# Adaptive-norm transformer block with causal attention and grouped mixture of experts

A Trainium2 kernel in Tile, and a series of changes to it. Each change is traced through the code, then its result is given.

The kernel walks 16 chunks of 512 tokens (two sequences of 256), with eight head pairs per chunk, in a software pipeline of 128 steps plus a short tail. In each step TensorE forms key-by-query scores in PSUM banks, VectorE adds `mask` and takes the row minimum of the negated scores, ScalarE takes the exponential with row sums, and the scaled values are summed two steps later. Portions of the norms, the routing and the row scatter are dealt into fixed places of the steps through `table`. Routed rows go to DRAM with indirect DMAs, and the expert phase then runs over lists of 512 rows using the same PSUM pools. Tile derives the semaphores from the accesses to each tile, and a tile takes its slot at its first write, after the earlier tile in that slot has been released.

## The inputs

The reference program's inputs, by name, type and shape:

~~~text
L0_attn_x: float32 [32, 256, 128]
L0_attn_W_qkv: float32 [3072, 128]
L0_attn_b_qkv: float32 [3072]
L0_attn_W_o: float32 [128, 1024]
L0_attn_b_o: float32 [128]
L0_ffn_gate_weight: float32 [32, 128]
L0_ffn_gate_bias: float32 [32]
L0_ffn_w_gate: float32 [32, 128, 64]
L0_ffn_w_up: float32 [32, 128, 64]
L0_ffn_w_down: float32 [32, 64, 128]
L0_ffn_shared_w_gate: float32 [128, 64]
L0_ffn_shared_w_up: float32 [128, 64]
L0_ffn_shared_w_down: float32 [64, 128]
L0_ffn_anchor_w_gate: float32 [16, 128, 32]
L0_ffn_anchor_w_up: float32 [16, 128, 32]
L0_ffn_anchor_w_down: float32 [16, 32, 128]
L0_c: float32 [32, 128]
L0_wmod: float32 [128, 768]
~~~

## The kernel

This version passes the check below. Parts that the changes do not touch are left out, as marked.

~~~python
from contextlib import ExitStack
import concourse.bass as bass
import concourse.tile as tile
from concourse import mybir
from concourse._compat import with_exitstack
from concourse.masks import make_identity
F32 = mybir.dt.float32
U32 = mybir.dt.uint32
AF = mybir.ActivationFunctionType
ALU = mybir.AluOpType
AX = mybir.AxisListType
PSUM = bass.MemoryType.PSUM
DRAM = bass.MemoryType.DRAM
P = 128
B, S, D = 32, 256, 128
H, DH = 16, 64
E, EI = 32, 64
NG = 4
EPG = E // NG
TOPK = 6
L, LI = 16, 32
SI = 64
CH = 512
NT = CH // P
BPC = CH // S
BLK = 32
NCH = B * S // CH
NP = H // 2
NE = E * EI // P
NA = L * LI // P
LN_EPS = 1e-5
RMS_EPS = 1.1920929e-07
BIG = 1e30
FILL = 2e30
MARK = 3e30
LISTS = 2 * B * S // CH + NG - 1
EARLY = 6
FIRST = 2 * (EARLY + 1) - (NG - 1)
LEVELS = (6, 8, 10, 12, 14, 15)
SPAN = B * S + CH
GW = EPG + L // NG + 1
OWN = 16
ROW = D + (NG - 1) * GW + OWN
NOWHERE = 4.0 * B * S
MAXT = B * S // CH
# ... lines 46 to 69 left out
):
# ... lines 71 to 74 left out
    const = ctx.enter_context(tc.tile_pool(name="const", bufs=1))
    wpool = ctx.enter_context(tc.tile_pool(name="weights", bufs=1))
    keep = ctx.enter_context(tc.tile_pool(name="keep", bufs=1))
    dram = ctx.enter_context(tc.tile_pool(name="scratch", bufs=1, space=DRAM))
    xin = ctx.enter_context(tc.tile_pool(name="xin", bufs=4))
    nin = ctx.enter_context(tc.tile_pool(name="nin", bufs=1))
    ln = ctx.enter_context(tc.tile_pool(name="ln", bufs=1))
    small = ctx.enter_context(tc.tile_pool(name="small", bufs=2))
    rt = ctx.enter_context(tc.tile_pool(name="route", bufs=1))
    rowp = ctx.enter_context(tc.tile_pool(name="rows", bufs=3))
    until_experts = ctx.enter_context(ExitStack())
    early = until_experts.enter_context(tc.tile_pool(name="early", bufs=1))
    def load(name, shape, src, eng, pool=early):
        t = pool.tile(shape, F32, tag=name, name=name)
        eng.dma_start(out=t, in_=src)
        return t
    ct_sb = load("ct_sb", [P, B], c_t, nc.sync)
    x0 = xin.tile([P, NT, D], F32, tag="xt", name="xt_0")
    nc.sync.dma_start(out=x0, in_=x_v[0])
    wmod_sb = early.tile([P, 6 * D], F32, tag="wmod_sb", name="wmod_sb")
    nc.sync.dma_start(out=wmod_sb[:, 0 : 2 * D], in_=wmod[:, 0 : 2 * D])
    bqk_sb = load("bqk_sb", [P, 2, NP], b_qk.rearrange("c p t -> p c t"), nc.scalar)
    wqkv_sb = early.tile([P, 3, H * DH], F32, tag="wqkv_sb", name="wqkv_sb")
    def load_qkv(c0, c1, f0, f1, eng):
        eng.dma_start(
            out=wqkv_sb[:, c0:c1, f0:f1],
            in_=w_qkv[c0:c1, :, f0:f1].rearrange("c m f -> m c f"),
        )
# ... lines 103 to 111 left out
    x1_in = xin.tile([P, NT, D], F32, tag="xt", name="xt_1")
    nc.sync.dma_start(out=x1_in, in_=x_v[1])
    gb_sb = load("gb_sb", [P, E], gate_b.partition_broadcast(P), nc.sync, wpool)
    wd_sb = wpool.tile([P, NE, D], F32, tag="wd_sb", name="wd_sb")
    ad_sb = wpool.tile([P, NA, D], F32, tag="ad_sb", name="ad_sb")
    sg_sb = wpool.tile([P, SI], F32, tag="sg_sb", name="sg_sb")
    su_sb = wpool.tile([P, SI], F32, tag="su_sb", name="su_sb")
    sd_sb = wpool.tile([P, D], F32, tag="sd_sb", name="sd_sb")
# ... lines 120 to 134 left out
    ident = const.tile([P, P], F32, tag="ident", name="ident")
    make_identity(nc, ident)
    mask = const.tile([P, 3, P], F32, tag="mask", name="mask")
    nc.gpsimd.memset(mask, 0.0)
    for blk, rows, base in ((0, slice(0, P), 0), (2, slice(0, DH), -DH), (2, slice(DH, P), 0)):
        nc.gpsimd.affine_select(
            out=mask[rows, blk, :],
            in_=mask[rows, blk, :],
            compare_op=ALU.is_ge,
            fill=BIG,
            base=base,
            pattern=[[1, P]],
            channel_multiplier=-1,
        )
    mask = mask.rearrange("p a b -> p (a b)")
    before = const.tile([P, NG, NG], F32, tag="before", name="before")
    nc.gpsimd.memset(before, 0.0)
    for g in range(1, NG):
        nc.gpsimd.memset(before[:, g, 0:g], 1.0)
    mhalf = const.tile([P, NT], F32, tag="mhalf", name="mhalf")
    nc.gpsimd.memset(mhalf, -0.5)
    behind = const.tile([P, P], F32, tag="behind", name="behind")
    nc.gpsimd.memset(behind, 0.0)
    nc.gpsimd.affine_select(
        out=behind, in_=behind, compare_op=ALU.is_ge, fill=1.0, base=0,
        pattern=[[-1, P]], channel_multiplier=1,
    )
    ones = const.tile([P, P], F32, tag="ones", name="ones")
    nc.gpsimd.memset(ones, 1.0)
    first = const.tile([P, 1], F32, tag="first", name="first")
    nc.gpsimd.memset(first, 0.0)
    nc.gpsimd.memset(first[0:1], 1.0)
    row_of = const.tile([P, NT], F32, tag="row_of", name="row_of")
    nc.gpsimd.iota(
        row_of, pattern=[[1, NT]], base=B * S, channel_multiplier=NT,
        allow_small_or_imprecise_dtypes=True,
    )
    tile_no = const.tile([P, LISTS, 1], F32, tag="tile_no", name="tile_no")
# ... lines 173 to 176 left out
    fulls = const.tile([P, 1, MAXT + 1], F32, tag="fulls", name="fulls")
    nc.gpsimd.iota(
        fulls, pattern=[[0, 1], [CH, MAXT + 1]], base=0, channel_multiplier=0,
        allow_small_or_imprecise_dtypes=True,
    )
    origin = const.tile([P, NG], F32, tag="origin", name="origin")
    nc.gpsimd.iota(
        origin, pattern=[[SPAN, NG]], base=0, channel_multiplier=0,
        allow_small_or_imprecise_dtypes=True,
    )
    rows_d = dram.tile([NG * SPAN + CH, ROW], F32, tag="rows_d", name="rows_d")
    blank = early.tile([P, NT, ROW], F32, tag="blank", name="blank")
# ... lines 189 to 191 left out
    BLANKS = (NG * SPAN + CH) // CH
    def write_blank(i):
        nc.sync.dma_start(
            out=rows_d[i * CH : (i + 1) * CH].rearrange("(p i) f -> p i f", i=NT), in_=blank
        )
    negbq = const.tile([P, NP], F32, tag="negbq", name="negbq")
    mod_dram = dram.tile([B, 6, D], F32, tag="mod_dram", name="mod_dram")
    gate_dram = dram.tile([B, D], F32, tag="gate_dram", name="gate_dram")
    nt_pool = until_experts.enter_context(tc.tile_pool(name="n_t", bufs=2))
    n_0 = nt_pool.tile([P, CH], F32, tag="n_t", name="n_t_0")
    ps_sc = ctx.enter_context(tc.tile_pool(name="ps_sc", bufs=1, space=PSUM))
    turns = [0]
    def score_bank(name, shape=(P, CH)):
        turns[0] += 1
        return ps_sc.tile(list(shape), F32, tag=f"sc{turns[0] % 4}", name=name)
    score_banks = [[score_bank(f"psc_{b}_{h}") for h in range(2)] for b in range(BPC)]
    for b in range(BPC):
        for h in range(2):
            nc.vector.memset(score_banks[b][h], 0.0)
    with tc.tile_pool(name="mod", bufs=1) as mp, tc.tile_pool(
        name="mod_ps", bufs=1, space=PSUM
    ) as mps:
        TPB = NT // BPC
        silb = mp.tile([P, BPC, P], F32, tag="silb", name="silb")
        nc.scalar.activation(silb, ct_sb[:, 0:BPC].unsqueeze(2).to_broadcast([P, BPC, P]), AF.Silu)
        sil = mp.tile([P, B], F32, tag="sil", name="sil")
        nc.scalar.activation(sil, ct_sb, AF.Silu)
        ex0 = mp.tile([P, 1], F32, tag="ex0", name="ex0")
        nc.scalar.activation(ex0, first, AF.Exp)
        pmb = mps.tile([P, BPC, 2, D], F32, tag="pmb", name="pmb")
        for b in range(BPC):
            nc.tensor.matmul(
                pmb[:, b].rearrange("p j d -> p (j d)"), silb[:, b, :], wmod_sb[:, 0 : 2 * D],
                start=True, stop=True,
            )
        pm = mps.tile([B, 2, 4, D], F32, tag="pm", name="pm")
        for n in range(2):
            nc.tensor.matmul(
                pm[:, n, 0:3].rearrange("b j d -> b (j d)"), sil,
                wmod_sb[:, 3 * n * D : 3 * (n + 1) * D], start=True, stop=True,
            )
        st0 = mp.tile([P, NT, 6], F32, tag="st0", name="st0")
        mv0 = mp.tile([P, NT, 2], F32, tag="mv0", name="mv0")
# ... lines 235 to 238 left out
        r0, nm0, ss0, rr0 = (
            mp.tile([P, NT], F32, tag=k, name=k) for k in ("r0", "nm0", "ss0", "rr0")
# ... lines 241 to 244 left out
        h0 = mp.tile([P, NT, D], F32, tag="h0", name="h0")
        pt0 = mps.tile([P, CH], F32, tag="pt0", name="pt0")
        for b in range(BPC):
# ... lines 248 to 258 left out
            for i in range(NT)[part]:
                sq0 = mp.tile([P, D], F32, tag="sq0", name=f"sq0_{i}")
# ... lines 261 to 263 left out
        mod = mp.tile([B, 7, D], F32, tag="mod", name="mod_sb")
        nc.vector.tensor_copy(mod[:, 0:3:2, :], pm[:, :, 0, :])
        nc.vector.tensor_scalar_add(mod[:, 1:4:2, :], pm[:, :, 1, :], 1.0)
        g, sgn = (mp.tile([B, 2, D], F32, tag=k, name=k) for k in ("g", "sgn"))
# ... lines 268 to 277 left out
        for i in range(NT):
            nc.vector.tensor_scalar_mul(h0[:, i, :], h0[:, i, :], rr0[:, i : i + 1])
            nc.tensor.transpose(pt0[:, i * P : (i + 1) * P], h0[:, i, :], ident)
        nc.scalar.copy(n_0, pt0)
        nc.vector.tensor_scalar_mul(negbq, bqk_sb[:, 0, :], -1.0)
    x1_all, h2_all = [], []
    for c in range(NCH):
        x1_all.append(keep.tile([P, NT, D], F32, tag=f"x1_{c}", name=f"x1_{c}"))
        h2_all.append(keep.tile([P, CH], F32, tag=f"h2_{c}", name=f"h2_{c}"))
    NS = NCH * NP
    LAG = 2
    HALF = NP // 2
    kept = const.tile([P, len(LEVELS), NG], F32, tag="kept", name="kept")
    with ExitStack() as actx:
        qk = until_experts.enter_context(tc.tile_pool(name="qk", bufs=3))
        vp = until_experts.enter_context(tc.tile_pool(name="v", bufs=2))
        st = until_experts.enter_context(tc.tile_pool(name="st", bufs=LAG + 2))
        vsp = until_experts.enter_context(tc.tile_pool(name="vs", bufs=2))
        zp = until_experts.enter_context(tc.tile_pool(name="z", bufs=2))
        hdp = actx.enter_context(tc.tile_pool(name="hd", bufs=2, space=DRAM))
        sp = until_experts.enter_context(tc.tile_pool(name="s", bufs=4 * (LAG + 1)))
        ps_mm = actx.enter_context(tc.tile_pool(name="ps_mm", bufs=2, space=PSUM))
        ps_av = actx.enter_context(tc.tile_pool(name="ps_av", bufs=1, space=PSUM))
        ps_wo = actx.enter_context(tc.tile_pool(name="ps_wo", bufs=1, space=PSUM))
        chunk = [{} for _ in range(NCH)]
# ... lines 303 to 305 left out
        def by_batch(row):
            return row.unsqueeze(2).to_broadcast([P, BPC, TPB, D])
        def tokens(t):
            return t.rearrange("p (b i) d -> p b i d", b=BPC)
        def rsqrt(src, eps, name):
            e = small.tile([P, NT], F32, tag="rs_in", name=f"{name}_in")
            nc.gpsimd.tensor_scalar_add(e, src, eps)
            r = small.tile([P, NT], F32, tag="rs_out", name=f"{name}_out")
            nc.gpsimd.tensor_tensor(r, e, mhalf, ALU.pow)
            return r
        def moments(src, name):
            stats = small.tile([P, NT, 6], F32, tag="stats", name=f"{name}_stats")
            for i in range(NT):
                nc.vector.bn_stats(stats[:, i, :], src[:, i, :])
            return stats
        def aggregate(stats, name):
            mv = small.tile([P, NT, 2], F32, tag="mv", name=f"{name}_mv")
            for i in range(NT):
                nc.vector.bn_aggr(mv[:, i, :], stats[:, i, :])
            return mv
        def normalized(src, mv, name):
            r = rsqrt(mv[:, :, 1], LN_EPS, name)
            nm = small.tile([P, NT], F32, tag="nm", name=f"{name}_nm")
            nc.gpsimd.tensor_tensor(nm, mv[:, :, 0], r, ALU.mult)
            nc.gpsimd.tensor_scalar_mul(nm, nm, -1.0)
            xh = ln.tile([P, NT, D], F32, tag=f"xh{name[:3]}", name=f"{name}_xh")
# ... lines 332 to 337 left out
        def modulated(dst, h, mb):
            for out_, op, j in ((h, ALU.mult, 1), (dst, ALU.add, 0)):
                for b in range(BPC):
                    part = slice(b * TPB, (b + 1) * TPB)
                    nc.gpsimd.tensor_tensor(
                        out_[:, part, :], h[:, part, :],
                        mb[:, b, j, :].unsqueeze(1).to_broadcast([P, TPB, D]), op,
                    )
        def load_blocks(dst, rows):
            return [
                nc.sync.dma_start(
                    out=dst[b * BLK : (b + 1) * BLK],
                    in_=rows[:, b * BLK : (b + 1) * BLK].rearrange("(x c) r -> c x r", c=BLK),
                )
                for b in range(P // BLK)
            ]
        def through_dram(src, tag, name):
            hd = hdp.tile([CH, D], F32, tag="hd", name=f"hd_{name}")
            nc.sync.dma_start(out=hd.rearrange("(i p) d -> p i d", p=P), in_=src)
            hb = ln.tile([P, CH // BLK, BLK], F32, tag=tag, name=f"hb_{name}")
            load_blocks(hb, hd)
            return hb.rearrange("p x r -> p (x r)")
        def batch_rows(c, first_row, tag):
            mb = nin.tile([P, BPC, 2, D], F32, tag=tag, name=f"{tag}_{c}")
            nc.sync.dma_start(
                out=mb,
                in_=mod_dram[c * BPC : (c + 1) * BPC, first_row : first_row + 2]
                .partition_broadcast(P),
            )
            return mb
        def load_x(c):
            xt = xin.tile([P, NT, D], F32, tag="xt", name=f"xt_{c}")
            nc.sync.dma_start(out=xt, in_=x_v[c])
            chunk[c].update(x=xt)
        def load_mod1(c):
            chunk[c]["mb"] = batch_rows(c, 0, "mb")
        def norm1_moments(c):
            chunk[c]["st1"] = moments(chunk[c]["x"], f"ln1_{c}")
        def norm1_aggregate(c):
            chunk[c]["mv1"] = aggregate(chunk[c].pop("st1"), f"ln1_{c}")
        def norm1_normalize(c):
            chunk[c]["h"] = normalized(chunk[c]["x"], chunk[c].pop("mv1"), f"ln1_{c}")
        def norm1_modulate(c):
            modulated(chunk[c]["h"], chunk[c]["h"], chunk[c].pop("mb"))
        def norm1_squares(c, half):
            if half == 0:
                chunk[c]["ss"] = small.tile([P, NT], F32, tag="ss", name=f"ss_{c}")
            for i in range(half * NT // 2, (half + 1) * NT // 2):
                sq = ln.tile([P, D], F32, tag="sq", name=f"sq_{c}_{i}")
                nc.scalar.activation(
                    sq, chunk[c]["h"][:, i, :], AF.Square, accum_out=chunk[c]["ss"][:, i : i + 1]
                )
        def norm1_scale(c):
            h = chunk[c]["h"]
            ms = small.tile([P, NT], F32, tag="ms", name=f"ms_{c}")
            nc.gpsimd.tensor_scalar_mul(ms, chunk[c].pop("ss"), 1.0 / D)
            r = rsqrt(ms, RMS_EPS, f"rms_{c}")
            for i in range(NT):
                nc.gpsimd.tensor_scalar_mul(h[:, i, :], h[:, i, :], r[:, i : i + 1])
        def norm1_turn(c):
            n_t = nt_pool.tile([P, CH], F32, tag="n_t", name=f"n_t_{c}")
            nc.vector.transpose(n_t, chunk[c].pop("hb"))
            chunk[c]["n"] = n_t
        def norm1_send(c):
            chunk[c]["hb"] = through_dram(chunk[c].pop("h"), "xhln1", f"ln1_{c}")
        def in_halves(ps, a, b, start=True, stop=True, exchanged=False):
            for h in range(2):
                r = slice(h * DH, (h + 1) * DH)
                to = slice((1 - h) * DH, (2 - h) * DH) if exchanged else r
                nc.tensor.matmul(ps[to], a[:, r], b, start=start, stop=stop)
        def values(h2, i):
            c, j = divmod(h2, 2)
            if i == 0:
                step_of["v", h2] = vp.tile([P, NT, CH], F32, tag="vt", name=f"v_{c}_{j}")
            pv = ps_mm.tile([P, CH], F32, tag="mm", name=f"pv_{c}_{j}_{i}")
            in_halves(
                pv, chunk[c]["n"][:, i * P : (i + 1) * P], wqkv_sb[:, 2, j * CH : (j + 1) * CH],
                exchanged=i % 2 == 1,
            )
            return lambda: nc.vector.tensor_add(
                step_of["v", h2][:, i, :], pv, bv_sb[:, j * CH : (j + 1) * CH]
            )
        def query_product(s):
            c, t = divmod(s, NP)
            pq = ps_mm.tile([P, CH], F32, tag="mm", name=f"pq_{s}")
            in_halves(pq, wqkv_sb[:, 0, t * P : (t + 1) * P], chunk[c]["n"])
            q = qk.tile([P, CH], F32, tag="q", name=f"q_{s}")
            step_of["q", s] = q
            return lambda: nc.vector.tensor_scalar(
                q, pq, -1.0, negbq[:, t : t + 1], ALU.mult, ALU.add
            )
        def key_product(s):
            c, t = divmod(s, NP)
            pk = ps_mm.tile([P, CH], F32, tag="mm", name=f"pk_{s}")
            in_halves(pk, wqkv_sb[:, 1, t * P : (t + 1) * P], chunk[c]["n"])
            k = qk.tile([P, CH], F32, tag="k", name=f"k_{s}")
            step_of["k", s] = k
            return lambda: nc.scalar.activation(
                k, pk, AF.Identity, bias=bqk_sb[:, 1, t : t + 1]
            )
        def score_products(s):
            q, k = step_of.pop(("q", s)), step_of.pop(("k", s))
            ps = []
            for b in range(BPC):
                o = b * S
                pb = score_banks[b]
                for n in range(S // DH):
                    half = (0, 1, 1, 0)[n]
                    for h in range(2):
                        r = slice(h * DH, (h + 1) * DH)
                        nc.tensor.matmul(
                            pb[h][
                                half * DH : (half + 1) * DH,
                                n // 2 * P + n * DH : n // 2 * P + S,
                            ],
                            k[r, o + n * DH : o + (n + 1) * DH],
                            q[r, o + n * DH : o + S],
                            start=True,
                            stop=True,
                        )
                ps.append(pb)
            step_of["ps", s] = ps
            step_of["spare"] = ps[1][1][:, 3 * P :]
            step_of["e", s] = [[None, None] for _ in range(BPC)]
            step_of["mn", s] = st.tile([P, BPC, 2, 2], F32, tag="mn", name=f"mn_{s}")
            step_of["sm", s] = st.tile([P, BPC, 2, 2], F32, tag="sm", name=f"sm_{s}")
        def lowest(s, b, h):
            ps, mn = step_of["ps", s][b][h], step_of["mn", s]
            e = sp.tile([P, 3 * P], F32, tag="e", name=f"e_{s}_{b}_{h}")
            step_of["e", s][b][h] = e
            for kb in range(2):
                cols = slice(0, 2 * P) if kb == 0 else slice(2 * P, 3 * P)
                nc.vector.tensor_tensor_reduce(
                    e[:, cols], ps[:, cols], mask[:, cols], 1.0, 3e38,
                    ALU.add, ALU.min, mn[:, b, kb, h : h + 1],
                )
        def exponential(s, b, h):
            e, mn, sm = step_of["e", s][b][h], step_of["mn", s], step_of["sm", s]
            for kb in range(2):
                cols = slice(0, 2 * P) if kb == 0 else slice(2 * P, 3 * P)
                nc.scalar.activation(
                    e[:, cols], e[:, cols], AF.Exp, bias=mn[:, b, kb, h : h + 1], scale=-1.0,
                    accum_out=sm[:, b, kb, h : h + 1],
                )
        def inverse_sums(s):
            sm = step_of.pop(("sm", s))
            rc = st.tile([P, BPC, 2, 2], F32, tag="rc", name=f"rc_{s}")
            nc.vector.reciprocal(
                rc.rearrange("p b k h -> p (b k h)"), sm.rearrange("p b k h -> p (b k h)")
            )
            step_of["rc", s] = rc
        def scaled_values(s):
            c, t = divmod(s, NP)
            vt, rc = step_of["v", s // HALF], step_of.pop(("rc", s))
            vs = vsp.tile([P, BPC * 2, 2, DH], F32, tag="vs", name=f"vs_{s}")
# ... lines 493 to 503 left out
        def weighted_sums(s):
            vs, es = step_of.pop(("vs", s)), step_of.pop(("e", s))
            pav = ps_av.tile([P, CH], F32, tag="av", name=f"pav_{s}")
# ... lines 507 to 519 left out
        def heads_out(s):
            z = zp.tile([P, CH], F32, tag="z", name=f"z_{s}")
            nc.scalar.copy(z, step_of.pop(("pav", s)))
            step_of["z", s] = z
        def project(s):
            c, t = divmod(s, NP)
            if t == 0:
                chunk[c]["po"] = ps_wo.tile([P, NT, D], F32, tag="po", name=f"po_{c}")
# ... lines 528 to 533 left out
        def load_mods(c):
            chunk[c]["mg"] = batch_rows(c, 4, "mg")
            chunk[c]["mb2"] = batch_rows(c, 2, "mb2")
        def rest_bias(c):
            x = tokens(chunk[c]["x"])
            for b in range(BPC):
                nc.gpsimd.tensor_tensor(
                    x[:, b], x[:, b], by_batch(chunk[c]["mg"][:, :, 1, :])[:, b], ALU.add
                )
        def rest_gate(c):
            o_t = ln.tile([P, NT, D], F32, tag="o_t", name=f"o_t_{c}")
            mg = chunk[c].pop("mg")
            for b in range(BPC):
                nc.vector.tensor_tensor(
                    tokens(o_t)[:, b], tokens(chunk[c]["po"])[:, b],
                    by_batch(mg[:, :, 0, :])[:, b], ALU.mult,
                )
            chunk[c]["o_t"] = o_t
        def rest_sum(c):
            nc.vector.tensor_add(x1_all[c], chunk[c].pop("x"), chunk[c].pop("o_t"))
        def norm2_moments(c):
            chunk[c]["st2"] = moments(x1_all[c], f"ln2_{c}")
        def norm2_aggregate(c):
            chunk[c]["mv2"] = aggregate(chunk[c].pop("st2"), f"ln2_{c}")
        def norm2_normalize(c):
            chunk[c]["xh"] = normalized(x1_all[c], chunk[c].pop("mv2"), f"ln2_{c}")
        def norm2_modulate(c):
            rows = rowp.tile([P, NT, ROW], F32, tag="rows", name=f"rows_{c}")
            nc.gpsimd.memset(rows[:, :, D + NG * GW :], 0.0)
            modulated(rows[:, :, 0:D], chunk[c].pop("xh"), chunk[c].pop("mb2"))
            chunk[c]["rows"] = rows
        def norm2_turn(c):
            nc.vector.transpose(h2_all[c], chunk[c].pop("hb2"))
        def norm2_send(c):
            chunk[c]["hb2"] = through_dram(chunk[c]["rows"][:, :, 0:D], "xhln2", f"ln2_{c}")
        def t_(shape, tag, c, dt=F32):
            return rt.tile([P, *shape], dt, tag=tag, name=f"{tag}_{c}")
        def spare(name):
            if "spare" in step_of:
                return step_of["spare"]
            return score_bank(name, (P, P))
        def route_logits(c):
            h2 = h2_all[c]
            pl = spare(f"pl_{c}").rearrange("p (i e) -> p i e", e=E)
            for i in range(NT):
                in_halves(pl[:, i, :], h2[:, i * P : (i + 1) * P], gw_sb)
            th = t_([NT, E], "th", c)
            nc.scalar.activation(th, pl, AF.Tanh, scale=0.5)
            chunk[c]["th"] = th
        def route_sigmoid(c):
            sig = t_([NT, E], "sig", c)
            nc.vector.tensor_scalar(sig, chunk[c].pop("th"), 0.5, 0.5, ALU.mult, ALU.add)
            chunk[c]["sig"] = sig
        def route_pairs(c):
            sc = t_([NT, E], "scb", c)
            nc.vector.tensor_add(sc, chunk[c]["sig"], gb_sb.unsqueeze(1).to_broadcast([P, NT, E]))
            scg = sc.rearrange("p t (g e) -> p (t g) e", g=NG)
            n = EPG // 2
            hi, lo = t_([NT * NG, n], "hi0", c), t_([NT * NG, n], "lo0", c)
            nc.vector.tensor_tensor(hi, scg[:, :, 0:n], scg[:, :, n:], ALU.max)
            nc.vector.tensor_tensor(lo, scg[:, :, 0:n], scg[:, :, n:], ALU.min)
            chunk[c].update(scg=scg, hi=hi, lo=lo)
        def route_merge(c, n):
            hi, lo = chunk[c]["hi"], chunk[c]["lo"]
            hi2, lo2 = t_([NT * NG, n], f"hi{n}", c), t_([NT * NG, n], f"lo{n}", c)
            mid = t_([NT * NG, n], f"mid{n}", c)
            nc.vector.tensor_tensor(hi2, hi[:, :, 0:n], hi[:, :, n:], ALU.max)
            nc.vector.tensor_tensor(mid, hi[:, :, 0:n], hi[:, :, n:], ALU.min)
            nc.vector.tensor_tensor(lo2, lo[:, :, 0:n], lo[:, :, n:], ALU.max)
            nc.vector.tensor_tensor(lo2, lo2, mid, ALU.max)
            chunk[c].update(hi=hi2, lo=lo2)
# ... lines 605 to 639 left out
        def new_counts(c):
            counts[c] = rt.tile([P, NT + 1, NG], F32, tag="cnt", name=f"cnt_{c}", bufs=2)
            return counts[c]
        def route_counts(c):
            cnt, gm = counts[c], chunk[c]["gm"]
            for i in range(NT):
                nc.gpsimd.tensor_tensor(cnt[:, i + 1, :], cnt[:, i, :], gm[:, i, :], ALU.add)
# ... lines 647 to 666 left out
        def route_place(c):
# ... lines 668 to 675 left out
            ix = rt.tile([P, 2, NT], U32, tag="ix", name=f"ix_{c}", bufs=2)
# ... lines 677 to 697 left out
        def route_marks(c, n):
            mk, m = chunk[c]["mk"], chunk[c].pop(f"m{n}")
            w = t_([NT, E + 8], f"w{n}", c)
            for i in range(NT):
                nc.vector.match_replace(
                    out=w[:, i, :], in_to_replace=m[:, i, :], in_values=mk[:, i, :],
                    imm_value=MARK,
                )
            chunk[c][f"w{n}"] = w
# ... lines 707 to 733 left out
        def route_send(c, n):
            rows, ix = chunk[c]["rows"], chunk[c]["ix"]
            i, k = divmod(n, 2)
            sent = nc.gpsimd.indirect_dma_start(
                out=rows_d[:, :],
                out_offset=bass.IndirectOffsetOnAxis(ap=ix[:, k, i : i + 1], axis=0),
                in_=rows[:, i, :],
                in_offset=None,
                bounds_check=NG * SPAN - 1,
                oob_is_err=False,
            )
            tc.declare_no_dep(sent.ins, group="rows", reason="each row is written once")
            tc.add_to_no_dep_group("rows", sent.ins)
            if c > EARLY:
                tc.declare_no_dep(
                    sent.ins, group="first tiles", reason="they hold rows of earlier chunks"
                )
                tc.add_to_no_dep_group("late rows", sent.ins)
        TOP, PROD, MID, END = range(4)
        NORM1 = 11
        table = [
            (-15, END, load_x),
            (-15, END, load_mod1),
            (-14, MID, norm1_moments),
            (-13, MID, norm1_aggregate),
            (-12, END, norm1_normalize),
            (-11, END, norm1_modulate),
            (-10, END, lambda c: norm1_squares(c, 0)),
            (-9, END, lambda c: norm1_squares(c, 1)),
            (-8, END, norm1_scale),
            (-7, END, norm1_send),
            (-4, TOP, norm1_turn),
            (7, END, load_mods),
            (9, END, rest_bias),
            (11, TOP, rest_gate),
            (12, MID, rest_sum),
            (13, MID, norm2_moments),
            (14, TOP, norm2_aggregate),
            (14, END, norm2_normalize),
            (15, END, norm2_modulate),
            (16, END, norm2_send),
            (19, TOP, norm2_turn),
            (19, PROD, route_logits),
            (20, MID, route_sigmoid),
            (21, TOP, route_pairs),
            (21, MID, lambda c: route_merge(c, 2)),
            (22, MID, lambda c: route_merge(c, 1)),
            (22, END, route_groups),
            (23, TOP, route_mask),
            (23, END, route_counts),
            (23, MID, route_top),
            (24, TOP, lambda c: route_marks(c, 6)),
            (24, PROD, route_ranks),
            (24, MID, lambda c: route_marks(c, 1)),
            (25, TOP, route_weights),
            (26, TOP, route_place),
            (26, END, route_write),
            *(
                (at, END, lambda c, n=n: route_send(c, n))
                for n, at in enumerate((27, 27, 27, 27, 28, 29, 29, 30))
            ),
        ]
        def k_(shape, tag, dt=F32):
            return const.tile([P, *shape], dt, tag=tag, name=tag)
        def i_(tag, pattern, base=0):
            t = k_([n for _, n in pattern], tag)
            nc.gpsimd.iota(
                t, pattern=pattern, base=base, channel_multiplier=0,
                allow_small_or_imprecise_dtypes=True,
            )
            return t
        full, taken = k_([1, NG], "full"), k_([1, NG], "taken")
        opened = k_([len(LEVELS), NG], "opened")
        def wide(tag, name, n, k):
            t = rt.tile([P, (LISTS - FIRST) * len(LEVELS) * NG], F32, tag=f"seg_{tag}", name=name)
            return t[:, 0 : n * k].rearrange("p (n k) -> p n k", k=k)
# ... lines 810 to 819 left out
        def sums_before(n_tiles, name):
            K = n_tiles.shape[1]
            ends = [rt.tile([P, 1, 32], F32, tag=f"ends{i}", name=f"{name}_{i}") for i in range(2)]
# ... lines 823 to 833 left out
        class Tiles:
            def __init__(self, n, segments, name):
                self.n, self.K, self.name = n, segments, name
                self.count, self.row = k_([segments], f"{name}_n"), k_([segments], f"{name}_r")
                self.where = k_([2, n], f"{name}_where")
                self.table = k_([2, n], f"{name}_table", U32)
            def steps(self):
                n, K, name = self.n, self.K, self.name
                box = {}
                def a():
                    box["begin"], box["end"] = sums_before(self.count, name)
                def b():
                    begin, end = box["begin"], box["end"]
                    no = tile_no[:, 0:n, :].to_broadcast([P, n, K])
                    box["in"] = wide("in", f"{name}_in", n, K)
                    box["ge"] = wide("ge", f"{name}_ge", n, K)
                    nc.vector.tensor_tensor(box["in"], no, begin.to_broadcast([P, n, K]), ALU.is_ge)
                    nc.vector.tensor_tensor(box["ge"], no, end.to_broadcast([P, n, K]), ALU.is_ge)
                def c():
                    nc.vector.tensor_sub(box["in"], box["in"], box["ge"])
                    nc.vector.scalar_tensor_tensor(
                        box["begin"][:, 0, :], box["begin"][:, 0, :], -float(CH), self.row,
                        ALU.mult, ALU.add,
                    )
                def d():
                    nc.vector.tensor_tensor(
                        box["ge"], box["in"], box["begin"].to_broadcast([P, n, K]), ALU.mult
                    )
                    nc.vector.tensor_reduce(self.where[:, 1, :], box["ge"], AX.X, ALU.add)
# ... lines 863 to 871 left out
                def f():
# ... lines 873 to 875 left out
                    past = rt.tile([P, n], F32, tag="seg_past", name=f"{name}_past")
# ... lines 877 to 879 left out
                    blank_ = rt.tile([P, n], F32, tag="seg_blank", name=f"{name}_blank")
# ... lines 881 to 885 left out
                def g():
                    nc.vector.tensor_copy(self.table, self.where)
# ... lines 888 to 890 left out
        def open_first():
            count_tiles(full, kept[:, 0:1, :], True)
            nc.vector.tensor_copy(first_tiles.count, full[:, 0, :])
            nc.vector.tensor_copy(first_tiles.row, origin)
        def count_taken():
            begin, _ = sums_before(full[:, 0, :], "tk")
            nc.vector.tensor_scalar(
                taken, begin, -1.0, float(FIRST), ALU.mult, ALU.add
            )
            nc.vector.tensor_scalar_max(taken, taken, 0.0)
            nc.vector.tensor_tensor(taken, taken, full, ALU.min)
# ... lines 902 to 915 left out
        for c in range(NCH):
            for at, where, portion in table[0 if c else NORM1 :]:
                if c == 1 and portion is load_x:
                    continue
# ... lines 920 to 922 left out
        def deal(s, where):
            for w, portion, c in portions.get(s, []):
                if w == where:
                    portion(c)
        for n, portion in enumerate([open_first, count_taken, *first_tiles.steps()]):
            portions.setdefault((EARLY + 4) * NP + n, []).append((END, lambda c, p=portion: p(), 0))
        nc.gpsimd.memset(new_counts(0), 0.0)
        nc.gpsimd.tensor_scalar_mul(counts[0][:, 0, :], origin, first)
# ... lines 931 to 939 left out
        blanks = list(range(BLANKS))
        for s in range(NS + LAG + 1):
            if s == NP + 1:
                late_loads()
            ahead = s + 2 < NS
            deal(s, TOP)
            if s < NS:
                score_products(s)
# ... lines 948 to 954 left out
            if LAG <= s < NS + LAG:
                weighted_sums(s - LAG)
                heads_out(s - LAG)
            deal(s, PROD)
            if s < NS:
                lowest(s, 1, 0)
# ... lines 961 to 978 left out
        rwp = actx.enter_context(tc.tile_pool(name="rw", bufs=4, reuse_waits="tile"))
        wp = actx.enter_context(tc.tile_pool(name="gw", bufs=3, reuse_waits="tile"))
        mp = actx.enter_context(tc.tile_pool(name="meta", bufs=3, reuse_waits="tile"))
        bcp = actx.enter_context(tc.tile_pool(name="bc", bufs=3, reuse_waits="tile"))
        yp = actx.enter_context(tc.tile_pool(name="y", bufs=3, reuse_waits="tile"))
        share = actx.enter_context(tc.tile_pool(name="share", bufs=6, reuse_waits="tile"))
        fin = actx.enter_context(tc.tile_pool(name="fin", bufs=4, reuse_waits="tile"))
        hid = actx.enter_context(tc.tile_pool(name="hid", bufs=3, reuse_waits="tile"))
        cwd = actx.enter_context(tc.tile_pool(name="cwd", bufs=3, space=DRAM))
        y_d = dram.tile([2 * B * S, D], F32, tag="y_d", name="y_d")
        KU = EPG * EI // P
        PAIRS = NCH // 2 - 1
        S_ = [{} for _ in range(NCH)]
        T = [{} for _ in range(LISTS)]
        for j in range(LISTS):
            T[j]["of"] = (first_tiles, j) if j < FIRST else (other_tiles, j - FIRST)
        def fetch_rows(j):
# ... lines 996 to 999 left out
            t["rw"] = rwp.tile([P, NT, OWN], F32, tag="rw", name=f"rw_{j}")
            t["rh"] = rwp.tile([P, CH // BLK, BLK], F32, tag="rh", name=f"rh_{j}")
# ... lines 1002 to 1017 left out
        def fetch_weights(j):
            t = T[j]
            g = t.pop("g_sp")
            for key, src, srca in (("wg", w_gate, an_gate), ("wu", w_up, an_up)):
                raw = wp.tile([P, KU * P + P], F32, tag=f"{key}r", name=f"{key}r_{j}")
# ... lines 1023 to 1027 left out
        def split_weights(j, key):
            t = T[j]
            raw = t[key]
            w = wp.tile([P, KU + 1, P], F32, tag=key, name=f"{key}_{j}", bufs=2)
# ... lines 1032 to 1040 left out
        def weights_turn(j):
            t = T[j]
            rw = t.pop("rw")
            t["ix"] = mp.tile([P, NT], U32, tag="ix", name=f"iy_{j}", bufs=5)
            nc.vector.tensor_copy(t["ix"], rw[:, :, GW - 1])
            pc = ps_mm.tile([NT * OWN, P], F32, tag="mm", name=f"pc_{j}")
            nc.tensor.transpose(pc, rw.rearrange("p i w -> p (i w)"), ident)
            cwt = mp.tile([NT * OWN, P], F32, tag="cwt", name=f"cwt_{j}", bufs=2)
            nc.scalar.copy(cwt, pc)
            cd = cwd.tile([OWN, CH], F32, tag="cd", name=f"cd_{j}")
            nc.sync.dma_start(out=cd.rearrange("w (i p) -> i w p", p=P), in_=cwt)
            t["cd"] = cd
        def weights_spread(j):
            t = T[j]
            cd = t.pop("cd")
            bt = bcp.tile([P, 2, CH], F32, tag="bt", name=f"bt_{j}")
            for n, part in enumerate((cd[0:EPG], cd[EPG : GW - 1])):
                of = part.shape[0]
                nc.sync.dma_start(
                    out=bt[:, n, :], in_=part.unsqueeze(0).to_broadcast([P // of, of, CH])
                )
            t["bt"] = bt
        def rows_turn(j):
            t = T[j]
            t["h"] = mp.tile([P, CH], F32, tag="h", name=f"h_{j}", bufs=2)
            nc.vector.transpose(t["h"], t.pop("rh").rearrange("p x r -> p (x r)"))
        def up(j, k, part):
            t = T[j]
            cols = slice(part.start * P, part.stop * P)
            pg, pu = (
                score_bank(f"{n}_{j}_{k}") for n in ("pg", "pu")
            )
            for ps, key in ((pg, "wg"), (pu, "wu")):
                nc.tensor.matmul(
                    ps[:, cols], t[key][k], t["h"][:, cols], start=True, stop=True
                )
            a = hid.tile([P, CH], F32, tag="a", name=f"a_{j}_{k}_{part.start}")
            nc.scalar.activation(a[:, cols], pg[:, cols], AF.Silu)
            nc.vector.tensor_mul(a[:, cols], a[:, cols], pu[:, cols])
            nc.vector.tensor_mul(a[:, cols], a[:, cols], t["bt"][:, k // KU, cols])
            return a
        def down(j, k, part, a):
            t = T[j]
            of, n = t["of"]
            if k == 0 and part.start == 0:
                t["g"] = nc.tensor.value_load(
                    of.table[0:1, 0, n : n + 1], min_val=0, max_val=NG - 1
                )
            if k == 0:
                t["py"] = (
                    ps_av.tile([P, NT, D], F32, tag="av", name=f"py_{j}_{part.start}")
                    if (j + (part.start == NT // 2)) % 2
                    else ps_wo.tile([P, NT, D], F32, tag="po", name=f"py_{j}_{part.start}")
# ... lines 1094 to 1099 left out
            for i in range(NT)[part]:
                nc.tensor.matmul(
                    t["py"][:, i, :], a[:, i * P : (i + 1) * P], w,
                    start=k == 0 and i == part.start, stop=k == KU and i == part.stop - 1,
                )
        def send(j, part):
            t = T[j]
            y = yp.tile([P, NT, D], F32, tag="y", name=f"y_{j}_{part.start}")
            nc.scalar.copy(y[:, part], t["py"][:, part])
            ix = t["ix"]
            for i in range(NT)[part]:
                sent = nc.gpsimd.indirect_dma_start(
# ... lines 1112 to 1115 left out
                    bounds_check=2 * B * S - 1,
                    oob_is_err=False,
                )
                tc.declare_no_dep(sent.ins, group="y", reason="each row is written once")
                tc.declare_no_dep(sent.ins, group="read y", reason="those tokens are complete")
                tc.add_to_no_dep_group("y", sent.ins)
        def shared_up(n):
            cs = 2 * n, 2 * n + 1
            pg, pu = (score_bank(f"{k}_{n}") for k in ("sg", "su"))
            for ps, w in ((pg, sg_sb), (pu, su_sb)):
                for h, c in enumerate(cs):
                    nc.tensor.matmul(
                        ps[h * SI : (h + 1) * SI], w, h2_all[c], start=True, stop=True
                    )
            a = hid.tile([P, CH], F32, tag="a", name=f"sa_{n}")
            nc.scalar.activation(a, pg, AF.Silu)
            nc.vector.tensor_mul(a, a, pu)
            return n, a
        def shared_down(n, a, banks):
            cs = 2 * n, 2 * n + 1
            py = [
                p.tile([P, NT, D], F32, tag=tag, name=f"sy_{c}")
                for c, (p, tag) in zip(cs, banks)
            ]
            for i in range(NT):
                for h in range(2):
                    nc.tensor.matmul(
                        py[h][:, i, :],
                        a[h * SI : (h + 1) * SI, i * P : (i + 1) * P],
                        sd_sb[h * SI : (h + 1) * SI],
                        start=True,
                        stop=True,
                    )
            for h, c in enumerate(cs):
# ... lines 1150 to 1161 left out
        def pass_load(c, queue=nc.sync):
            t = S_[c]
            t["s"] = [
                share.tile([P, NT, D], F32, tag="s", name=f"s{k}_{c}") for k in range(2)
# ... lines 1166 to 1174 left out
        def load_gate(c):
            S_[c]["gate"] = fin.tile([P, BPC, D], F32, tag="gate", name=f"gate_{c}")
            nc.sync.dma_start(
                out=S_[c]["gate"],
                in_=gate_dram[c * BPC : (c + 1) * BPC].partition_broadcast(P),
            )
# ... lines 1181 to 1189 left out
        def pass_rest(c, b):
            s0, s1 = (tokens(s)[:, b] for s in S_[c]["s"])
            part = slice(b * TPB, (b + 1) * TPB)
            nc.vector.tensor_add(s0, s0, s1)
            nc.vector.tensor_tensor(s0, s0, by_batch(S_[c]["gate"])[:, b], ALU.mult)
            nc.vector.tensor_add(s0, s0, x1_all[c][:, part])
            nc.sync.dma_start(out=out_v[c][:, part], in_=s0)
        def pass_out(c):
            s0 = S_[c]["s"][0]
            nc.vector.tensor_add(s0, s0, x1_all[c])
            nc.sync.dma_start(out=out_v[c], in_=s0)
# ... lines 1201 to 1286 left out
def kernel(**inputs):
# ... lines 1288 to 1292 left out
    def get(name):
        return _np.asarray(inputs["L0_" + name])
# ... lines 1295 to 1318 left out
    for name, a in host.items():
        a = _np.ascontiguousarray(a)
        arrays[f"in_{name}_dram"] = a
        args.append(
            nc.dram_tensor(
# ... lines 1324 to 1326 left out
    args.append(nc.dram_tensor("out_0_dram", (B * S, D), F32, kind="ExternalOutput").ap())
# ... lines 1328 to 1332 left out
~~~

## The check

Each version is built for the chip and then run in the instruction-level simulator with its race detector on. The run must end, and the outputs must be finite and agree with the reference within bounds. A version can fail by a data race (a PSUM bank conflict among them), a semaphore race, a deadlock, NaN or inf, wrong values, a read of memory that it has not written, or a refusal by the build. The simulator fills memory that was never written with NaN and refuses most reads of bytes that still belong to an earlier tile. Tile gives a tile its slot at its first write; tiles of one tag take their slots in the order in which the code first writes them, while other ready work may be reordered; a deadlock over slots is found when the kernel is built.

## Change 1, to the kernel above

~~~diff
--- before.py
+++ after.py
@@ -199,15 +199,6 @@
     gate_dram = dram.tile([B, D], F32, tag="gate_dram", name="gate_dram")
     nt_pool = until_experts.enter_context(tc.tile_pool(name="n_t", bufs=2))
     n_0 = nt_pool.tile([P, CH], F32, tag="n_t", name="n_t_0")
-    ps_sc = ctx.enter_context(tc.tile_pool(name="ps_sc", bufs=1, space=PSUM))
-    turns = [0]
-    def score_bank(name, shape=(P, CH)):
-        turns[0] += 1
-        return ps_sc.tile(list(shape), F32, tag=f"sc{turns[0] % 4}", name=name)
-    score_banks = [[score_bank(f"psc_{b}_{h}") for h in range(2)] for b in range(BPC)]
-    for b in range(BPC):
-        for h in range(2):
-            nc.vector.memset(score_banks[b][h], 0.0)
     with tc.tile_pool(name="mod", bufs=1) as mp, tc.tile_pool(
         name="mod_ps", bufs=1, space=PSUM
     ) as mps:
@@ -296,9 +287,18 @@
         zp = until_experts.enter_context(tc.tile_pool(name="z", bufs=2))
         hdp = actx.enter_context(tc.tile_pool(name="hd", bufs=2, space=DRAM))
         sp = until_experts.enter_context(tc.tile_pool(name="s", bufs=4 * (LAG + 1)))
+        ps_sc = actx.enter_context(tc.tile_pool(name="ps_sc", bufs=1, space=PSUM))
         ps_mm = actx.enter_context(tc.tile_pool(name="ps_mm", bufs=2, space=PSUM))
         ps_av = actx.enter_context(tc.tile_pool(name="ps_av", bufs=1, space=PSUM))
         ps_wo = actx.enter_context(tc.tile_pool(name="ps_wo", bufs=1, space=PSUM))
+        turns = [0]
+        def score_bank(name, shape=(P, CH)):
+            turns[0] += 1
+            return ps_sc.tile(list(shape), F32, tag=f"sc{turns[0] % 4}", name=name)
+        score_banks = [[score_bank(f"psc_{b}_{h}") for h in range(2)] for b in range(BPC)]
+        for b in range(BPC):
+            for h in range(2):
+                nc.vector.memset(score_banks[b][h], 0.0)
         chunk = [{} for _ in range(NCH)]
         chunk[0].update(x=x0, n=n_0)
         chunk[1].update(x=x1_in)
~~~

The change moves the `ps_sc` pool, `score_bank` and the zeroing of `score_banks` from before the `mod` block to inside `actx`, after `mod_ps` has closed. Two things are to be checked: whether the `score_banks` memsets wait for the last accesses to `pmb`, `pm` and `pt0` in any bank they take over, and whether every use of `ps_sc` falls within `actx`.

`pmb` holds 2 × 2 × 128 = 512 floats per partition, one 2 KiB bank; `pm` holds 1,024, two banks; `pt0` holds 512, one bank. All belong to `mod_ps`, whose `with` ends before `ps_sc` is opened. A tile's release depends on every accessor: for `pm` these include the vector copies into `mod`, for `pt0` the line `nc.scalar.copy(n_0, pt0)`. A memset that takes over such a bank is held until that release, even across engines. These accessors need no score bank, so no wait closes a circle, and each score matmul follows the memset of its bank as a write after a write.

`actx` now opens `ps_sc` with 4 tags × 1 bank, `ps_mm` with 2, `ps_av` with 1 and `ps_wo` with 1: eight banks, all that a partition has. `score_products`, `spare`, `up` and `shared_up` stand inside the same `with`. The result of `up` goes to `down`, whose `py` comes from `ps_av` or `ps_wo`, pools of `actx` too. The pool is open for all its users.

Verdict: it passes the check.

Result: the version passed the check.

## Change 2, to the kernel above

~~~diff
--- before.py
+++ after.py
@@ -411,8 +411,7 @@
                 step_of["v", h2] = vp.tile([P, NT, CH], F32, tag="vt", name=f"v_{c}_{j}")
             pv = ps_mm.tile([P, CH], F32, tag="mm", name=f"pv_{c}_{j}_{i}")
             in_halves(
-                pv, chunk[c]["n"][:, i * P : (i + 1) * P], wqkv_sb[:, 2, j * CH : (j + 1) * CH],
-                exchanged=i % 2 == 1,
+                pv, chunk[c]["n"][:, i * P : (i + 1) * P], wqkv_sb[:, 2, j * CH : (j + 1) * CH]
             )
             return lambda: nc.vector.tensor_add(
                 step_of["v", h2][:, i, :], pv, bv_sb[:, j * CH : (j + 1) * CH]
~~~

The change drops `exchanged=i % 2 == 1` from the call in `values`, so each `pv` is written with its two partition halves in plain order. Two things are to be checked: whether the rows of odd blocks in `vt` follow the key order that `half = (0, 1, 1, 0)[n]` gives the scores, and whether both halves of `pv` are written before the `tensor_add`.

In `score_products`, n = 2 has half 1 and n = 3 has half 0. Keys 128–191 of a sequence therefore lie on partitions 64–127 and keys 192–255 on partitions 0–63; `mask` block 2 and the row sums in `sm` follow that order. Block i = 2b + 1 of `vt` holds tokens 128–255 of sequence b. Without `exchanged`, `to` equals `r`, so token 128 + p lands on partition p. `scaled_values` takes `vt` with `rc`, and `weighted_sums` takes `vs` with `e`. The Trainium skill's page on TensorE gives a matmul as `lhsT.T @ rhs`, a sum over partitions, so row p of one meets row p of the other. For p below 64 the weight of key 192 + p meets the value of token 128 + p; the upper half is swapped likewise.

The two matmuls of `in_halves` write partitions 0–63 and 64–127 of `pv`, and the `tensor_add` waits for both, so this place holds. Everything is finite, but queries 128–255 sum values of the wrong tokens.

Verdict: it gives wrong values.

Result: the version gave wrong values.

~~~text
output 0 (32, 256, 128): relative error 2.773e-01 (under 2e-2 is asked for); farthest at (16, 255, 61): -3.1170449256896973 for 1.4495177268981934
~~~

## Change 3, on top of change 1

~~~diff
--- before.py
+++ after.py
@@ -287,18 +287,10 @@
         zp = until_experts.enter_context(tc.tile_pool(name="z", bufs=2))
         hdp = actx.enter_context(tc.tile_pool(name="hd", bufs=2, space=DRAM))
         sp = until_experts.enter_context(tc.tile_pool(name="s", bufs=4 * (LAG + 1)))
-        ps_sc = actx.enter_context(tc.tile_pool(name="ps_sc", bufs=1, space=PSUM))
+        ps_sc = actx.enter_context(tc.tile_pool(name="ps_sc", bufs=4, space=PSUM))
         ps_mm = actx.enter_context(tc.tile_pool(name="ps_mm", bufs=2, space=PSUM))
         ps_av = actx.enter_context(tc.tile_pool(name="ps_av", bufs=1, space=PSUM))
         ps_wo = actx.enter_context(tc.tile_pool(name="ps_wo", bufs=1, space=PSUM))
-        turns = [0]
-        def score_bank(name, shape=(P, CH)):
-            turns[0] += 1
-            return ps_sc.tile(list(shape), F32, tag=f"sc{turns[0] % 4}", name=name)
-        score_banks = [[score_bank(f"psc_{b}_{h}") for h in range(2)] for b in range(BPC)]
-        for b in range(BPC):
-            for h in range(2):
-                nc.vector.memset(score_banks[b][h], 0.0)
         chunk = [{} for _ in range(NCH)]
         chunk[0].update(x=x0, n=n_0)
         chunk[1].update(x=x1_in)
@@ -440,7 +432,10 @@
             ps = []
             for b in range(BPC):
                 o = b * S
-                pb = score_banks[b]
+                pb = [
+                    ps_sc.tile([P, CH], F32, tag="sc", name=f"psc_{s}_{b}_{h}")
+                    for h in range(2)
+                ]
                 for n in range(S // DH):
                     half = (0, 1, 1, 0)[n]
                     for h in range(2):
@@ -571,7 +566,7 @@
         def spare(name):
             if "spare" in step_of:
                 return step_of["spare"]
-            return score_bank(name, (P, P))
+            return ps_sc.tile([P, P], F32, tag="sc", name=name)
         def route_logits(c):
             h2 = h2_all[c]
             pl = spare(f"pl_{c}").rearrange("p (i e) -> p i e", e=E)
@@ -937,6 +932,8 @@
             values(0, i)()
         query_product(1)()
         key_product(1)()
+        for n in range(2 * BPC):
+            nc.vector.memset(ps_sc.tile([P, CH], F32, tag="sc", name=f"clear_{n}"), 0.0)
         blanks = list(range(BLANKS))
         for s in range(NS + LAG + 1):
             if s == NP + 1:
@@ -1068,7 +1065,7 @@
             t = T[j]
             cols = slice(part.start * P, part.stop * P)
             pg, pu = (
-                score_bank(f"{n}_{j}_{k}") for n in ("pg", "pu")
+                ps_sc.tile([P, CH], F32, tag="sc", name=f"{n}_{j}_{k}") for n in ("pg", "pu")
             )
             for ps, key in ((pg, "wg"), (pu, "wu")):
                 nc.tensor.matmul(
@@ -1121,7 +1118,7 @@
                 tc.add_to_no_dep_group("y", sent.ins)
         def shared_up(n):
             cs = 2 * n, 2 * n + 1
-            pg, pu = (score_bank(f"{k}_{n}") for k in ("sg", "su"))
+            pg, pu = (ps_sc.tile([P, CH], F32, tag="sc", name=f"{k}_{n}") for k in ("sg", "su"))
             for ps, w in ((pg, sg_sb), (pu, su_sb)):
                 for h, c in enumerate(cs):
                     nc.tensor.matmul(
~~~

The change replaces the four persistent `score_banks` by `sc` tiles from a four-buffer `ps_sc`, allocated at each step, and zeroes four `clear_{n}` tiles once before the loop. Two things are to be checked: whether every element that `lowest` reads of `psc_{s}_{b}_{h}` is written in that same tile, and whether each `sc` slot is released before its next tile's first write.

Each `psc` tile gets four matmuls. n = 0 writes partitions 0–63, columns 0–255; n = 1 writes partitions 64–127, columns 64–255; n = 2 writes partitions 64–127, columns 256–383; n = 3 writes partitions 0–63, columns 320–383. `lowest` reads columns 0–383 on all 128 partitions. Two blocks of 64 × 64 are read but not written in that tile: partitions 64–127 of columns 0–63, and partitions 0–63 of columns 256–319. The four `clear_{n}` tiles fill the four `sc` slots, so the fifth tile, with s, b and h all 0, takes the slot of n = 0. The zeros in its two blocks were written through the `clear` tile, and those bytes still belong to it. The simulator refuses that read.

Slot release is in order: a tile's matmuls and its `lowest` need nothing from the next step's tiles. The read in step 0 fails regardless.

Only the simulator's ownership rule is broken. On a chip both blocks would hold finite zeros under `BIG` and get weight 0.

Verdict: it reads memory that it has not written, or goes out of bounds.

Result: the version read memory that it had not written, or went out of bounds.

~~~text
RuntimeError: Attempt to read data for psum tensor psc_0_0_0_381 (id: 16) accessed memory that's potentially conflicting with
  - clear_0_373 (line 936, id: 12)
~~~

## Change 4, to the kernel above

~~~diff
--- before.py
+++ after.py
@@ -136,13 +136,13 @@
     make_identity(nc, ident)
     mask = const.tile([P, 3, P], F32, tag="mask", name="mask")
     nc.gpsimd.memset(mask, 0.0)
-    for blk, rows, base in ((0, slice(0, P), 0), (2, slice(0, DH), -DH), (2, slice(DH, P), 0)):
+    for blk in (0, 2):
         nc.gpsimd.affine_select(
-            out=mask[rows, blk, :],
-            in_=mask[rows, blk, :],
+            out=mask[:, blk, :],
+            in_=mask[:, blk, :],
             compare_op=ALU.is_ge,
             fill=BIG,
-            base=base,
+            base=0,
             pattern=[[1, P]],
             channel_multiplier=-1,
         )
@@ -199,15 +199,6 @@
     gate_dram = dram.tile([B, D], F32, tag="gate_dram", name="gate_dram")
     nt_pool = until_experts.enter_context(tc.tile_pool(name="n_t", bufs=2))
     n_0 = nt_pool.tile([P, CH], F32, tag="n_t", name="n_t_0")
-    ps_sc = ctx.enter_context(tc.tile_pool(name="ps_sc", bufs=1, space=PSUM))
-    turns = [0]
-    def score_bank(name, shape=(P, CH)):
-        turns[0] += 1
-        return ps_sc.tile(list(shape), F32, tag=f"sc{turns[0] % 4}", name=name)
-    score_banks = [[score_bank(f"psc_{b}_{h}") for h in range(2)] for b in range(BPC)]
-    for b in range(BPC):
-        for h in range(2):
-            nc.vector.memset(score_banks[b][h], 0.0)
     with tc.tile_pool(name="mod", bufs=1) as mp, tc.tile_pool(
         name="mod_ps", bufs=1, space=PSUM
     ) as mps:
@@ -296,6 +287,7 @@
         zp = until_experts.enter_context(tc.tile_pool(name="z", bufs=2))
         hdp = actx.enter_context(tc.tile_pool(name="hd", bufs=2, space=DRAM))
         sp = until_experts.enter_context(tc.tile_pool(name="s", bufs=4 * (LAG + 1)))
+        ps_sc = actx.enter_context(tc.tile_pool(name="ps_sc", bufs=4, space=PSUM))
         ps_mm = actx.enter_context(tc.tile_pool(name="ps_mm", bufs=2, space=PSUM))
         ps_av = actx.enter_context(tc.tile_pool(name="ps_av", bufs=1, space=PSUM))
         ps_wo = actx.enter_context(tc.tile_pool(name="ps_wo", bufs=1, space=PSUM))
@@ -400,19 +392,17 @@
             chunk[c]["n"] = n_t
         def norm1_send(c):
             chunk[c]["hb"] = through_dram(chunk[c].pop("h"), "xhln1", f"ln1_{c}")
-        def in_halves(ps, a, b, start=True, stop=True, exchanged=False):
+        def in_halves(ps, a, b, start=True, stop=True):
             for h in range(2):
                 r = slice(h * DH, (h + 1) * DH)
-                to = slice((1 - h) * DH, (2 - h) * DH) if exchanged else r
-                nc.tensor.matmul(ps[to], a[:, r], b, start=start, stop=stop)
+                nc.tensor.matmul(ps[r], a[:, r], b, start=start, stop=stop)
         def values(h2, i):
             c, j = divmod(h2, 2)
             if i == 0:
                 step_of["v", h2] = vp.tile([P, NT, CH], F32, tag="vt", name=f"v_{c}_{j}")
             pv = ps_mm.tile([P, CH], F32, tag="mm", name=f"pv_{c}_{j}_{i}")
             in_halves(
-                pv, chunk[c]["n"][:, i * P : (i + 1) * P], wqkv_sb[:, 2, j * CH : (j + 1) * CH],
-                exchanged=i % 2 == 1,
+                pv, chunk[c]["n"][:, i * P : (i + 1) * P], wqkv_sb[:, 2, j * CH : (j + 1) * CH]
             )
             return lambda: nc.vector.tensor_add(
                 step_of["v", h2][:, i, :], pv, bv_sb[:, j * CH : (j + 1) * CH]
@@ -440,18 +430,18 @@
             ps = []
             for b in range(BPC):
                 o = b * S
-                pb = score_banks[b]
-                for n in range(S // DH):
-                    half = (0, 1, 1, 0)[n]
+                pb = [
+                    ps_sc.tile([P, CH], F32, tag="sc", name=f"psc_{s}_{b}_{h}")
+                    for h in range(2)
+                ]
+                for kb in range(2):
+                    cols = slice(0, 2 * P) if kb == 0 else slice(2 * P, 3 * P)
                     for h in range(2):
                         r = slice(h * DH, (h + 1) * DH)
                         nc.tensor.matmul(
-                            pb[h][
-                                half * DH : (half + 1) * DH,
-                                n // 2 * P + n * DH : n // 2 * P + S,
-                            ],
-                            k[r, o + n * DH : o + (n + 1) * DH],
-                            q[r, o + n * DH : o + S],
+                            pb[h][:, cols],
+                            k[r, o + kb * P : o + (kb + 1) * P],
+                            q[r, o + kb * P : o + S],
                             start=True,
                             stop=True,
                         )
@@ -571,7 +561,7 @@
         def spare(name):
             if "spare" in step_of:
                 return step_of["spare"]
-            return score_bank(name, (P, P))
+            return ps_sc.tile([P, P], F32, tag="sc", name=name)
         def route_logits(c):
             h2 = h2_all[c]
             pl = spare(f"pl_{c}").rearrange("p (i e) -> p i e", e=E)
@@ -1068,7 +1058,7 @@
             t = T[j]
             cols = slice(part.start * P, part.stop * P)
             pg, pu = (
-                score_bank(f"{n}_{j}_{k}") for n in ("pg", "pu")
+                ps_sc.tile([P, CH], F32, tag="sc", name=f"{n}_{j}_{k}") for n in ("pg", "pu")
             )
             for ps, key in ((pg, "wg"), (pu, "wu")):
                 nc.tensor.matmul(
@@ -1121,7 +1111,7 @@
                 tc.add_to_no_dep_group("y", sent.ins)
         def shared_up(n):
             cs = 2 * n, 2 * n + 1
-            pg, pu = (score_bank(f"{k}_{n}") for k in ("sg", "su"))
+            pg, pu = (ps_sc.tile([P, CH], F32, tag="sc", name=f"{k}_{n}") for k in ("sg", "su"))
             for ps, w in ((pg, sg_sb), (pu, su_sb)):
                 for h, c in enumerate(cs):
                     nc.tensor.matmul(
~~~

The change computes scores as full blocks in rotating `sc` tiles without initial zeroing, and puts the mask and `values` in plain row order. Two things are to be checked: whether the two matmuls per head write every column that `lowest` reads in each new tile, and whether scores, `mask` and `vt` place the same key on the same partition.

For each head, kb = 0 multiplies 128 keys by 256 queries into columns 0–255, and kb = 1 multiplies 128 keys by 128 queries into columns 256–383. Both outputs span 128 partitions. `lowest` reads exactly columns 0–255 and 256–383, so every element it reads is written in the same `psc` tile and no earlier contents show. The second `start=True` falls in the same bank, but by the Trainium skill's page on PSUM it clears written-bits and not data, and neither block accumulates. The pools take 4 + 2 + 1 + 1 = 8 banks. A slot comes back after the tile's matmuls, its `lowest` and any `route_logits` or `route_ranks` on its spare columns; none of these needs a later `sc` tile.

The left operand `k[r, o + kb * P : o + (kb + 1) * P]` puts key kb × 128 + p on partition p. Both selects keep 0 where column − p ≥ 0 and fill `BIG` elsewhere. In block 0 that compares query with key p; in block 2 it compares query 128 + column with key 128 + p. Block 1 stays 0, since queries 128–255 see all of keys 0–127. `in_halves` writes `ps[r]` from `a[:, r]`, so block 2b + kb of `vt` holds token kb × 128 + p on partition p. The three orders agree.

Verdict: it passes the check.

Result: the version passed the check.

## Change 5, on top of change 1

~~~diff
--- before.py
+++ after.py
@@ -136,13 +136,13 @@
     make_identity(nc, ident)
     mask = const.tile([P, 3, P], F32, tag="mask", name="mask")
     nc.gpsimd.memset(mask, 0.0)
-    for blk, rows, base in ((0, slice(0, P), 0), (2, slice(0, DH), -DH), (2, slice(DH, P), 0)):
+    for blk in (0, 2):
         nc.gpsimd.affine_select(
-            out=mask[rows, blk, :],
-            in_=mask[rows, blk, :],
+            out=mask[:, blk, :],
+            in_=mask[:, blk, :],
             compare_op=ALU.is_ge,
             fill=BIG,
-            base=base,
+            base=0,
             pattern=[[1, P]],
             channel_multiplier=-1,
         )
~~~

The change builds `mask` blocks 0 and 2 with one identical `affine_select` each, over all partitions with base 0. Two things are to be checked: whether `BIG` in block 2 falls on exactly the later keys in the row order that `score_products` writes, and whether each region of `score_banks` that no matmul writes but `lowest` reads lies under `BIG`.

`score_products` still uses `half = (0, 1, 1, 0)[n]`. In columns 256–383, partition p below 64 holds key 192 + p, and partition p from 64 up holds key 128 + (p − 64). Column j of this block is query 128 + j. The new select puts `BIG` where j < p. Key 192 + p should be hidden while j < 64 + p, so each lower row exposes 64 queries that precede its key. Key 128 + (p − 64) should be hidden only while j < p − 64, so each upper row hides 64 queries that may see it. That is 4,096 pairs exposed and 4,096 hidden in every second key block.

No matmul writes partitions 64–127 of columns 0–63, which lie under `BIG` since j < 64 ≤ p. None writes partitions 0–63 of columns 256–319 either; there `BIG` covers only j < p, and 2,080 of 4,096 memset zeros enter as scores.

All of it is finite. `mn`, `sm` and the exponentials are taken over the wrong queries, so the attention of the second half of each sequence has wrong values.

Verdict: it gives wrong values.

Result: the version gave wrong values.

~~~text
output 0 (32, 256, 128): relative error 2.162e-01 (under 2e-2 is asked for); farthest at (10, 255, 8): -2.7856924533843994 for 1.3763551712036133
~~~

## Change 6, on top of change 4

~~~diff
--- before.py
+++ after.py
@@ -136,13 +136,13 @@
     make_identity(nc, ident)
     mask = const.tile([P, 3, P], F32, tag="mask", name="mask")
     nc.gpsimd.memset(mask, 0.0)
-    for blk in (0, 2):
+    for blk, rows, base in ((0, slice(0, P), 0), (2, slice(0, DH), -DH), (2, slice(DH, P), 0)):
         nc.gpsimd.affine_select(
-            out=mask[:, blk, :],
-            in_=mask[:, blk, :],
+            out=mask[rows, blk, :],
+            in_=mask[rows, blk, :],
             compare_op=ALU.is_ge,
             fill=BIG,
-            base=0,
+            base=base,
             pattern=[[1, P]],
             channel_multiplier=-1,
         )
~~~

The change builds block 2 of `mask` in two partition halves with bases `-DH` and 0, leaving block 0 as one select with base 0. Two things are to be checked: whether `BIG` in block 2 covers exactly the later keys in the row order that `score_products` writes, and whether that row order is also the one `values` gives `vt`.

In the version it starts from, kb = 1 writes `k[r, o + kb * P : o + (kb + 1) * P]` over all 128 partitions, so key 128 + p stands on partition p. Column j of block 2 is query 128 + j, and the pair must be hidden exactly while j < p. The new select for rows 0–63 has base `-DH` and fills `BIG` while j < 64 + p, so each row loses the 64 queries j = p to p + 63. The select for rows 64–127 counts its channels from the slice start with base 0, and fills `BIG` only while j < p − 64. Each of those rows then shows its key to the 64 earlier queries j = p − 64 to p − 1. Per block 4,096 allowed pairs vanish and 4,096 forbidden ones appear.

`values` calls `in_halves` without an exchange, so `vt` also holds token 128 + p on partition p. Scores and values agree; `mask` alone follows another order. All columns read are written and finite, but the minima, the sums and the weights use the wrong pairs, and the output values are wrong.

Verdict: it gives wrong values.

Result: the version gave wrong values.

~~~text
output 0 (32, 256, 128): relative error 2.323e-01 (under 2e-2 is asked for); farthest at (10, 255, 8): -2.7017722129821777 for 1.3763551712036133
~~~

## Change 7, to the kernel above

~~~diff
--- before.py
+++ after.py
@@ -749,7 +749,7 @@
                     sent.ins, group="first tiles", reason="they hold rows of earlier chunks"
                 )
                 tc.add_to_no_dep_group("late rows", sent.ins)
-        TOP, PROD, MID, END = range(4)
+        TOP, PROD, MID, END, LAST = range(5)
         NORM1 = 11
         table = [
             (-15, END, load_x),
@@ -768,14 +768,14 @@
             (11, TOP, rest_gate),
             (12, MID, rest_sum),
             (13, MID, norm2_moments),
-            (14, TOP, norm2_aggregate),
+            (14, PROD, norm2_aggregate),
             (14, END, norm2_normalize),
             (15, END, norm2_modulate),
             (16, END, norm2_send),
-            (19, TOP, norm2_turn),
+            (19, PROD, norm2_turn),
             (19, PROD, route_logits),
             (20, MID, route_sigmoid),
-            (21, TOP, route_pairs),
+            (21, PROD, route_pairs),
             (21, MID, lambda c: route_merge(c, 2)),
             (22, MID, lambda c: route_merge(c, 1)),
             (22, END, route_groups),
~~~

The change moves `norm2_aggregate`, `norm2_turn` and `route_pairs` from `TOP` to `PROD` of their steps and adds an unused constant `LAST`. Two things are to be checked: whether `norm2_turn` is still traced before the `route_logits` of the same chunk that reads `h2_all[c]`, and whether `norm2_aggregate` and `route_pairs` still precede `norm2_normalize` and `route_merge`, which use their results.

`deal` walks a step's list and calls the portions whose place matches. `norm2_turn` and `route_logits` are now both at (19, PROD), and the row of `norm2_turn` stands above the other in `table`, so the transpose into `h2_all[c]` is traced first. The matmuls of `in_halves` read that tile and wait for the transpose as a read after a write. Its source `hb2` was loaded by `norm2_send` at offset 16.

The constants number the places of a step in order: TOP, PROD, MID, END. `norm2_aggregate` takes `st2` from (13, MID) and feeds `norm2_normalize` at (14, END). `route_pairs` takes `sig` from (20, MID) and feeds `route_merge` at (21, MID). The calls printed between TOP and PROD, `score_products(s)`, `weighted_sums(s - LAG)` and `heads_out(s - LAG)`, touch none of these tiles. The `stats` tile is freed one place later in the same step, and with NP = 8 the next `norm1_moments` falls four steps on. `hb2` holds the one `xhln2` buffer until `norm2_turn`, and `norm2_normalize` of the next chunk writes that tag again three steps on. No row uses `LAST`. Each producer still precedes its reader.

Verdict: it passes the check.

Result: the version passed the check.

## Change 8, to the kernel above

~~~diff
--- before.py
+++ after.py
@@ -299,6 +299,14 @@
         ps_mm = actx.enter_context(tc.tile_pool(name="ps_mm", bufs=2, space=PSUM))
         ps_av = actx.enter_context(tc.tile_pool(name="ps_av", bufs=1, space=PSUM))
         ps_wo = actx.enter_context(tc.tile_pool(name="ps_wo", bufs=1, space=PSUM))
+        turns = [0]
+        def score_bank(name, shape=(P, CH)):
+            turns[0] += 1
+            return ps_sc.tile(list(shape), F32, tag=f"sc{turns[0] % 4}", name=name)
+        score_banks = [[score_bank(f"psc_{b}_{h}") for h in range(2)] for b in range(BPC)]
+        for b in range(BPC):
+            for h in range(2):
+                nc.vector.memset(score_banks[b][h], 0.0)
         chunk = [{} for _ in range(NCH)]
         chunk[0].update(x=x0, n=n_0)
         chunk[1].update(x=x1_in)
~~~

The change defines `turns`, `score_bank` and `score_banks` a second time inside `actx`, allocating and zeroing four more tiles from the same `ps_sc`. Two things are to be checked: whether the first four tiles release their `sc0` to `sc3` slots for the second four, and whether all later code uses only the second `score_banks`.

The second block sets `turns` back to `[0]`, so its four tiles take tags sc1, sc2, sc3 and sc0 again, each with one buffer. The first four tiles were written by their memsets before the `mod` block, and a release waits only for a tile's own accessors. The second memset of each tag waits for that release, and the first memset needs nothing that follows, so no circle arises. No pool is added: `ps_sc` keeps 4 banks beside 2 + 1 + 1, which is 8. Each new tile is [P, CH], a whole 2 KiB bank, and is zeroed in full. The parts that `score_products` leaves unwritten and `lowest` reads therefore hold zeros written in that same tile.

`score_banks`, `score_bank` and `turns` are names of one function, rebound before `score_products`, `spare`, `up` and `shared_up` are defined. Those look the names up when called, so `pb = score_banks[b]` gives the second tiles and the counter continues from 4. None of the four users touches the first four tiles.

Verdict: it passes the check.

Result: the version passed the check.
